# A change to a kernel

A Trainium2 kernel in raw Bass. Each change is traced through the code before it is run; then its result is given, and at the end why.

## The inputs

From the reference program:

~~~python
kernel_name = 'mk_recurrent_d1_jaxref_r8_9edaf7'
_drawn_inputs = setup_inputs
def setup_inputs(seed: int=0):
    np.random.seed(seed)
    _w = jnp.asarray
    def _L0_attn_setup():
        import jax, jax.numpy as jnp
        import numpy as np
        import math
        B, S, D = (1, 256, 512)
        H, KV, HD = (32, 8, 128)
        GROUPS = H // KV
        SYS_LEN, IMG_LEN = (35, 72)
        ENH, SUP = (1.5, 0.5)
        ROPE_BASE = 10000.0
        def _rope_cos_sin(seq_len, dtype):
            inv_freq = 1.0 / ROPE_BASE ** (jnp.arange(0, HD, 2, dtype=jnp.float32) / HD)
            pos = jnp.arange(seq_len, dtype=jnp.float32)
            freqs = pos[:, None] * inv_freq[None, :]
            emb = jnp.concatenate([freqs, freqs], axis=-1)
            return (jnp.cos(emb).astype(dtype), jnp.sin(emb).astype(dtype))
        def _rotate_half(x):
            x1, x2 = (x[..., :HD // 2], x[..., HD // 2:])
            return jnp.concatenate([-x2, x1], axis=-1)
        key = jax.random.key(seed)
        ks = jax.random.split(key, 5)
        scale = 0.02
        return {'hidden_states': jax.random.normal(ks[0], (B, S, D), dtype=jnp.float32), 'wq': jax.random.normal(ks[1], (H * HD, D), dtype=jnp.float32) * scale, 'wk': jax.random.normal(ks[2], (KV * HD, D), dtype=jnp.float32) * scale, 'wv': jax.random.normal(ks[3], (KV * HD, D), dtype=jnp.float32) * scale, 'wo': jax.random.normal(ks[4], (D, H * HD), dtype=jnp.float32) * scale}
    _L0_attn_in = _L0_attn_setup()
    def _L0_ffn_setup():
        import jax, jax.numpy as jnp
        import numpy as np
        LORA_SCALE = 16.0 / jnp.sqrt(16.0)
        TOP_K = 2
        key = jax.random.key(seed)
        k1, k2, k3, k4 = jax.random.split(key, 4)
        B_, S, D, O, E, R = (4, 256, 512, 512, 4, 16)
        x = jax.random.normal(k1, (B_, S, D), dtype=jnp.float32)
        router_w = jax.random.normal(k2, (E, D), dtype=jnp.float32) * 0.02
        A = jax.random.normal(k3, (E, R, D), dtype=jnp.float32) * 0.02
        B = jax.random.normal(k4, (O,), dtype=jnp.float32)
        B = jax.random.normal(k4, (E, O, R), dtype=jnp.float32) * 0.02
        return {'x': x, 'router_w': router_w, 'A': A, 'B': B}
    _L0_ffn_in = _L0_ffn_setup()
    _d = {'L0_attn_hidden_states': _L0_attn_in['hidden_states'], 'L0_attn_wq': _L0_attn_in['wq'], 'L0_attn_wk': _L0_attn_in['wk'], 'L0_attn_wv': _L0_attn_in['wv'], 'L0_attn_wo': _L0_attn_in['wo'], 'L0_ffn_router_w': _L0_ffn_in['router_w'], 'L0_ffn_A': _L0_ffn_in['A'], 'L0_ffn_B': _L0_ffn_in['B']}
    _x0 = _d['L0_attn_hidden_states']
    _d['L0_attn_hidden_states'] = jax.random.normal(jax.random.fold_in(jax.random.key(seed), 1), (8, 256, 512), dtype=_x0.dtype)
    del _x0
    return _d
def setup_inputs(seed=0):
    import zlib
    import numpy as np
    out = dict(_drawn_inputs(seed))
    spreads = {}
    factors = {'L0_attn_wq': 8.0,
     'L0_attn_wk': 8.0,
     'L0_attn_wv': 8.0,
     'L0_attn_wo': 8.0,
     'L0_ffn_router_w': 8.0,
     'L0_ffn_A': 8.0,
     'L0_ffn_B': 8.0}
    for name, (base, spread) in spreads.items():
        noise = np.random.default_rng([zlib.crc32(name.encode()), seed]).standard_normal(out[name].shape)
        drawn = base * np.exp(spread * noise) if base else spread * noise
        out[name] = jnp.asarray(drawn.astype(out[name].dtype))
    for name, factor in factors.items():
        out[name] = (out[name] * factor).astype(out[name].dtype)
    return out
~~~

## The kernel

This version passes the check below. Parts that the changes do not touch are left out, as marked.

~~~python
from contextlib import ExitStack
import numpy as np
import concourse.bass as bass
from concourse import mybir
F32 = mybir.dt.float32
F32R = mybir.dt.float32r
ALU = mybir.AluOpType
ACT = mybir.ActivationFunctionType
AX = mybir.AxisListType
P = 128
BATCHES, SEQ, DM = 8, 256, 512
HEADS, KV_HEADS, HD = 32, 8, 128
GROUP = HEADS // KV_HEADS
EXPERTS, RANK = 4, 16
# ... lines 15 to 18 left out
TOKENS = BATCHES * SEQ
TILES = TOKENS // P
BLOCK = 2 * SEQ
BLOCKS = TOKENS // BLOCK
BLOCK_TILES = BLOCK // P
UNITS = KV_HEADS * BLOCKS
# ... lines 25 to 28 left out
WK, WQ, WV, WO = 0, 1, 5, 6
CHUNKS = 10
AR = EXPERTS * RANK + EXPERTS
ER = EXPERTS * RANK
T_COSQ, T_SINQ, T_COSK, T_SINK, T_MASK, T_RATIO, T_IDENT = 0, 256, 512, 768, 1024, 1280, 1408
# ... lines 34 to 40 stand in the diff
LAST = UNITS - 1
def loop(eng, first, end, body):
    with eng.Fori(first, end) as i:
        body(i)
def build(nc, x, w_seq, a_r, b_t, tables, out):
# ... lines 46 to 49 left out
    with ctx:
# ... lines 51 to 86 left out
        v_hi = sb("v_hi", [P, BLOCK_TILES, HD], F32R)
        v_lo = sb("v_lo", [P, BLOCK_TILES, HD], F32R)
# ... lines 89 to 92 left out
        v_T = sb("v_T", [P, BLOCK])
# ... lines 94 to 107 left out
        ident = tab[:, T_IDENT:T_IDENT + P]
        bank_a = pb("bank_a", [P, 512])
        bank_b = pb("bank_b", [P, 512])
        pair = [pb("pair0", [P, 2, 512]), pb("pair1", [P, 2, 512])]
        pv_ps = pb("pv_ps", [P, 512])
        o_ps = pb("o_ps", [P, 512])
# ... lines 114 to 132 left out
        xlo_done = sem("xlo_done")
# ... lines 134 to 147 left out
        proj_done = [sem(f"proj_done_{k}") for k in KINDS + ["v"]]
# ... lines 149 to 151 left out
        cos_done = [sem(f"cos_done_{k}") for k in KINDS]
        sum_done = [sem(f"sum_done_{k}") for k in KINDS]
        qhi_done = [sem(f"qhi_done_{k}") for k in KINDS]
        q_ready = [sem(f"q_ready_{k}") for k in KINDS]
        vT_done = sem("vT_done")
        vhi_done = sem("vhi_done")
        v_ready = sem("v_ready")
# ... lines 159 to 165 left out
        probs_ready = sem("probs_ready")
        pT_ps = sem("pT_ps")
        pThi_done = sem("pThi_done")
        pT_ready = sem("pT_ready")
        pv_done = sem("pv_done")
        attnhi_done = sem("attnhi_done")
        attn_ready = sem("attn_ready")
        o_done = sem("o_done")
        y_added = sem("y_added")
# ... lines 175 to 178 left out
        X_FIRST = 2 * BLOCK_TILES
        SIDE_X = TILES - X_FIRST
        THROUGH = ("x", "ar", "mt", "gt", "d")
        steps = [("x", t) for t in range(X_FIRST, TILES)]
        for b in range(BLOCKS):
            steps += [("ar", b), ("mt", b)]
# ... lines 185 to 201 stand in the diff
            if uses > SIDE_X:
                eng.wait_ge(side_out, uses - SIDE_X)
            elif uses:
                eng.wait_ge(xlo_done, X_FIRST + uses)
        silu_at = {i: before + 1 - SIDE_X for what, i, before in side_plan.values() if what == "d"}
        last_d = max(at for at, (what, _, _) in side_plan.items() if what == "d")
# ... lines 208 to 210 left out
        def is_unit(u, n):
            return isinstance(u, int) and u == n
        def value(eng, v):
            return v if isinstance(v, int) else eng.snap(v)
# ... lines 215 to 221 stand in the diff
                sp.dma_start(x_sb[:, t, :], x_t[t, :, :]).then_inc(x0_in[t], 16)
            for c in range(len(landing)):
                sp.dma_start(landing[c], w_seq[c, :, :]).then_inc(land_in[c], 16)
            for b in range(1, BLOCKS):
# ... lines 226 to 231 left out
            def load_chunk(g, c):
                before = (c - 2) % CHUNKS
# ... lines 234 to 269 left out
        def _(pool):
# ... lines 271 to 274 left out
            def inverse_std(b, t=None):
                s = slice(BLOCK_TILES * b, BLOCK_TILES * (b + 1)) if t is None else slice(t, t + 1)
                n = BLOCK_TILES if t is None else 1
                pool.wait_ge(vareps_done, BLOCK_TILES + b if t is None else t + 1)
                nc.gpsimd.tensor_tensor(rstd[:, s], meanvar[:, s, 1], minus_half[:, 0:n], ALU.pow).then_inc(rstd_done, 1)
# ... lines 280 to 287 left out
            def first_low(c):
                pool.wait_ge(whi_done, c + 1)
                nc.gpsimd.tensor_tensor(w_lo[:, c, :], landing[c], w_hi[:, c, :].bitcast(F32), ALU.subtract)\
                    .then_inc(w_ready[c], 1)
# ... lines 292 to 297 left out
            def add_residual(t, s):
                y = y_sum[:, t, :]
                pool.wait_ge(y_gated, t + 1)
                nc.gpsimd.tensor_tensor(y, y, xg[s][0], ALU.add).then_inc(y_final, 1)
            for t in range(BLOCK_TILES):
                inverse_std(0, t)
            for c in range(WQ + 2):
                first_low(c)
            inverse_std(1)
# ... lines 307 to 377 stand in the diff
                    mm = nc.tensor.matmul(dst, w(a, c), xs[:, c, bass.ds(x0, BLOCK)], start=(c == 0 and n == 0),
                                          stop=(c == DC - 1 and n == 2))
            return mm
        def turn_x(t, bank):
            nc.tensor.wait_ge(norm_done, t + 1)
            for c in range(DC):
                mm = nc.tensor.transpose(bank[:, c * P:(c + 1) * P], x_sb[:, t, c * P:(c + 1) * P], ident)
            mm.then_inc(xpose_done, 1)
        def pe_side(u, j, p):
            side = side_at(u, j, p)
            if side is None:
                return
            pe = nc.tensor
# ... lines 391 to 397 stand in the diff
            t0 = BLOCK_TILES * i
            if what == "x":
                if before == 0:
                    pe.wait_ge(xlo_done, X_FIRST)
# ... lines 402 to 407 left out
            elif what == "mt":
                for t in range(BLOCK_TILES):
                    mm = nc.tensor.transpose(o_ps[:, AR * t:AR * (t + 1)], mid_T[:, t * P:(t + 1) * P],
                                             ident[0:AR, 0:AR])
                mm.then_inc(side_ps, 1)
            elif what == "gt":
# ... lines 414 to 416 left out
                for t in range(BLOCK_TILES):
                    mm = nc.tensor.transpose(o_ps[0:ER, t * P:(t + 1) * P], mid[:, t0 + t, 0:ER], ident)
                mm.then_inc(side_ps, 1)
# ... lines 420 to 423 left out
        def project(kind, bank, chunk, x0, weights):
            nc.tensor.wait_ge(w_ready[chunk], weights)
            three_pass(bank[:, :], lambda w, c: (w_hi, w_lo)[w][:, chunk, c * P:(c + 1) * P], x0)\
# ... lines 427 to 433 stand in the diff
            k0, k1 = slice(SEQ * b, SEQ * b + P), slice(SEQ * b, SEQ * b + SEQ)
            late = slice(SEQ * b + P, SEQ * b + SEQ)
            for h in range(2):
# ... lines 437 to 440 left out
                for n, (a, k) in enumerate(((q_hi, k_hi), (q_hi, k_lo), (q_lo, k_hi))):
                    mm = nc.tensor.matmul(ps[:, h, 2 * P:], a[:, head, late], k[:, k1], start=(n == 0), stop=(n == 2))
            mm.then_inc(scores_done, 1)
        def turn_probs(j):
            ps = pair[j % 2]
            for h in range(2):
                for s in range(ROWS // P):
                    mm = nc.tensor.transpose(ps[:, h, s * P:(s + 1) * P], probs[:, j % 2, h, s * P:(s + 1) * P], ident)
            mm.then_inc(pT_ps, 1)
        def prob_value(j):
# ... lines 451 to 454 left out
            for i, (dst, v, kb, p, c) in enumerate(parts):
                mm = nc.tensor.matmul(dst, v[:, 2 * b + kb, :], p[:, :, c:c + (P if kb else SEQ)], start=(i == 0), stop=(i == 5))
            mm.then_inc(pv_done, 1)
        def output_heads(b, t, bank, heads, weights=None):
            rows = slice(SEQ * b + P * t, SEQ * b + P * (t + 1))
            for h in heads:
                if weights is not None:
                    nc.tensor.wait_ge(w_ready[WO + h], weights)
                for i, (a, w) in enumerate(((attn_hi, w_hi), (attn_hi, w_lo), (attn_lo, w_hi))):
# ... lines 464 to 532 stand in the diff
            def keep_clock(columns, times):
                for _ in range(times):
                    nc.tensor.matmul(o_ps[:, 0:columns], ident, tab[:, 0:columns], start=True, stop=True)
# ... lines 536 to 539 left out
            keep_clock(512, 1)
            pe.wait_ge(xlo_done, BLOCK_TILES)
            project(K, bank_a, WK, 0, 1)
# ... lines 543 to 571 stand in the diff
                output_heads(1, t, (bank_a, bank_b)[t], range(0, 2))
            pe.wait_ge(attn_ready, n)
            for t in range(2):
                output_heads(1, t, (bank_a, bank_b)[t], range(2, GROUP)).then_inc(o_done, 1)
        def x_high(t, bank):
            nc.scalar.wait_ge(xpose_done, t + 1)
            nc.scalar.activation(xT_hi[:, :, t * P:(t + 1) * P], bank.rearrange("p (c t) -> p c t", c=DC),
                                 ACT.Copy).then_inc(xhi_done, 1)
        def store_silu(t):
            nc.scalar.wait_ge(side_out, silu_at[t])
            nc.scalar.dma_start(g_dram[t, :, :], silu[:, t % 2, :]).then_inc(gate_out[t % 2], 16)
        def act_side(u, j, p):
# ... lines 584 to 617 left out
        def q_high(kind, count, used):
            act = nc.scalar
            act.wait_ge(sum_done[kind], count)
            if used is not None:
                act.wait_ge(scores_done, used)
            nc.scalar.activation(q_hi[:, kind - H0, :], cosx[:, BUF[kind], :], ACT.Copy).then_inc(qhi_done[kind], 1)
        def k_high(count, used):
            act = nc.scalar
            act.wait_ge(sum_done[K], count)
            if used is not None:
                act.wait_ge(scores_done, used)
            nc.scalar.activation(k_hi, k_full[:, :], ACT.Copy).then_inc(qhi_done[K], 1)
        def copy_vT(count, before_count):
            act = nc.scalar
# ... lines 632 to 644 stand in the diff
            nc.scalar.activation(probs[:, j % 2, :, 0:P], pair[j % 2][:, :, P:2 * P], ACT.Copy).then_inc(hilo_done, 1)
        def exponents(j, done):
            act = nc.scalar
            act.wait_ge(masked_done, done)
# ... lines 649 to 655 left out
        def normalise_rows(j, done):
# ... lines 657 to 664 left out
        def rows_high(j, done, before):
            act = nc.scalar
            act.wait_ge(pT_ps, done)
            if before is not None:
                act.wait_ge(pv_done, before)
            nc.scalar.activation(pT_hi[:, :, :], pair[j % 2][:, :, 0:ROWS], ACT.Copy).then_inc(pThi_done, 1)
        def attn_high(j, done, old):
            act = nc.scalar
            act.wait_ge(pv_done, done)
            if old is not None:
                act.wait_ge(o_done, old)
# ... lines 676 to 723 stand in the diff
            nc.scalar.dma_start(bT, b_t).then_inc(bT_in, 16)
            def first_high(c):
                nc.scalar.wait_ge(land_in[c], 16)
                nc.scalar.activation(w_hi[:, c, :], landing[c], ACT.Copy).then_inc(whi_done, 1)
            for t in range(BLOCK_TILES - 1):
                x_high(t, first_banks[t])
            first_high(WK)
            x_high(BLOCK_TILES - 1, first_banks[BLOCK_TILES - 1])
# ... lines 732 to 763 stand in the diff
            for t in tiles:
                ins = nc.vector.bn_stats(stats[:, t % BLOCK_TILES, :], x_sb[:, t, :])
            ins.then_inc(stat_done, 1)
            dve.wait_ge(stat_done, count)
# ... lines 768 to 778 left out
        def block_statistics(b):
            nc.vector.wait_ge(x_in[b], 16)
            statistics(range(BLOCK_TILES * b, BLOCK_TILES * (b + 1)), BLOCK_TILES + b)
        def block_normalise(b):
            normalise(range(BLOCK_TILES * b, BLOCK_TILES * (b + 1)), BLOCK_TILES + b)
# ... lines 784 to 857 left out
        def cos_product(kind, bank, count, old=None, old_count=None):
# ... lines 859 to 866 left out
        def rotate(kind, count):
# ... lines 868 to 872 left out
        def q_low(kind, count):
            nc.vector.wait_ge(qhi_done[kind], count)
            h = kind - H0
            nc.vector.tensor_tensor(q_lo[:, h, :], cosx[:, BUF[kind], :], q_hi[:, h, :].bitcast(F32), ALU.subtract)\
                .then_inc(q_ready[kind], 1)
        def k_low(count):
            nc.vector.wait_ge(qhi_done[K], count)
# ... lines 880 to 886 stand in the diff
            s = (slice(None), slice(2 * (j % 2), 2 * (j % 2) + 2), slice(SEQ * (j // 2), SEQ * (j // 2 + 1)))
            nc.vector.tensor_tensor(attn_lo[s], pv_ps[:, :].rearrange("p (h q) -> p h q", h=2),
                                    attn_hi[s].bitcast(F32), ALU.subtract).then_inc(attn_ready, 1)
        def rows_low(j, done):
            nc.vector.wait_ge(pThi_done, done)
            nc.vector.tensor_tensor(pT_lo[:, :, :], pair[j % 2][:, :, 0:ROWS], pT_hi[:, :, :].bitcast(F32),
                                    ALU.subtract).then_inc(pT_ready, 1)
        def mask_rows(j, done):
# ... lines 895 to 914 left out
        def row_inverse(done):
            nc.vector.wait_ge(exp_done, done)
            nc.vector.reciprocal(row_inv[:, :], row_sum[:, :]).then_inc(inv_done, 1)
        def add_tile(tile, done, start=False, final=None, bank=o_ps, xg_set=None, tail=False):
# ... lines 919 to 924 left out
            nc.vector.tensor_tensor(y, bank[:, :], y, ALU.add).then_inc(y_added, 1)
            if final is None:
                return
            dve.wait_ge(y_added, done)
            dve.wait_ge(xg_in[xg_set], value(dve, 32 * (final // 2 + 1)) if xg_set < 2 else 32)
            nc.vector.tensor_tensor(y, y, xg[xg_set][1], ALU.mult).then_inc(y_gated, 1)
            if tail:
# ... lines 932 to 995 stand in the diff
                dve.wait_ge(x0_in[t], 16)
                statistics([t], t + 1)
                if t > 0:
# ... lines 999 to 1004 left out
            cos_product(K, bank_a, 1)
            block_normalise(1)
            cos_product(H0, bank_b, 1)
# ... lines 1008 to 1036 stand in the diff
                add_tile(t, n - 1 + i, final=t, bank=(bank_a, bank_b)[i], xg_set=2 * i, tail=True)
def kernel(**inputs):
    import concourse.bacc as bacc
# ... lines 1040 to 1047 left out
    ar = np.concatenate([np.asarray(inputs["L0_ffn_A"]).reshape(EXPERTS * RANK, DM),
# ... lines 1049 to 1070 left out
~~~

## The check

Each version is built for the chip and then run in the instruction-level simulator with its race detector on. The run must end, and the outputs must be finite and agree with the reference within bounds. A version can fail by a data race, a semaphore race, a deadlock, NaN or inf, wrong values, a read of memory that it has not written, or a refusal by the build. The simulator fills memory that was never written with NaN and refuses most reads of bytes that still belong to an earlier tile. The race detector takes semaphore waits and drains, with what follows from them, as order. Queue order serves between TensorE's matmuls and transposes, except in the row-tile case below; on another engine it does not order a compute instruction's write after an earlier compute instruction's read, whatever the distance. It also counts as data races, when nothing orders them, two engines on one PSUM bank and 32-partition quadrant, reads included; two matmuls from different row tiles of one tiling mode into one bank and quadrant; and two Pool instructions in which different Q7 cores both read or both write the same 16 partitions, the cores being counted from each operand's start partition. A wait on an engine's compute instruction covers its earlier compute instructions. Most reads of SBUF or PSUM bytes last written under another tensor's name are refused, padding included.

## Change 1, to the kernel above

~~~diff
--- before.py
+++ after.py
@@ -34,7 +34,7 @@
 T_COLS = 1536
 K, H0, H1, H2, H3 = range(5)
 KINDS = ["k", "h0", "h1", "h2", "h3"]
-BUF = {K: 0, H0: 1, H1: 0, H2: 1, H3: 0}
+BUF = {K: 0, H0: 1, H1: 1, H2: 0, H3: 1}
 V = 5
 WRITTEN = 7
 FINAL = UNITS - BLOCKS
@@ -185,17 +185,17 @@
         steps += [("route", 0), ("exp", 0), ("route", 1)]
         for b in range(BLOCKS):
             steps += [("gt", b)] + [("d", BLOCK_TILES * b + t) for t in range(BLOCK_TILES)]
-        places = [(0, 1, 3), (0, 2, 0), (0, 2, 3), (0, 3, 0), (0, 3, 3), (1, 0, 0), (1, 0, 3), (1, 1, 0)]
-        places += [(1, 2, 3), (1, 3, 0), (1, 3, 3), (2, 0, 0), (2, 0, 3), (2, 1, 0), (2, 1, 3), (2, 2, 0)]
-        places += [(2, 2, 1), (2, 2, 2), (2, 2, 3)]
-        later = [(u, j, p) for u in range(2, WRITTEN) for j in range(4) for p in (0, 3)]
-        places += [at for at in later if at >= (2, 3, 0)][:20]
+        free = [(u, j, p) for u in range(WRITTEN) for j in (1, 2) for p in range(4)]
+        places = [at for at in free if at <= (0, 2, 1)] + [(1, 1, 0), (1, 1, 1)]
+        places += [at for at in free if at >= (1, 2, 1) and at[2] != 3][:len(steps) - len(places)]
         assert len(places) == len(steps)
         side_plan, through_ps = {}, 0
         for place, (what, i) in zip(places, steps):
             side_plan[place] = (what, i, through_ps)
             through_ps += what in THROUGH
-        assert all(at < (3, 2, 0) for at, (what, _, _) in side_plan.items() if what in ("x", "ar", "mt", "route", "exp"))
+        assert all(at < (3, 3, 0) for at, (what, _, _) in side_plan.items() if what in ("x", "ar", "mt", "route", "exp"))
+        assert all(at < (0, 2, 2) for at, (what, i, _) in side_plan.items() if what == "x" and i < X_FIRST + BLOCK_TILES)
+        assert all(at < (1, 2, 2) for at, (what, _, _) in side_plan.items() if what == "x")
         def side_uses(u, j, p):
             return sum(1 for at, (what, _, _) in side_plan.items() if at < (u, j, p) and what in THROUGH)
         def wait_side(eng, uses):
@@ -215,7 +215,7 @@
         def slots(eng, u):
             return {c: value(eng, 4 * u + c) for c in range(-2, 8)}
         def units(eng, u):
-            return [value(eng, u + c) if c else u for c in range(3)]
+            return [value(eng, u + c) if c else u for c in range(4)]
         @block.sync
         def _(sp):
             for t in range(BLOCK_TILES):
@@ -307,71 +307,70 @@
             first_low(WQ + 2)
             pool.wait_ge(tables_in, 16)
             sin_product(K, 1)
+            first_low(WV)
+            sin_product(H0, 1)
             first_low(WQ + 3)
-            sin_product(H0, 1)
-            first_low(WV)
             sin_product(H1, 1)
             sin_product(H2, 1)
             sin_product(H3, 1)
+            sin_product(H0, 2)
+            inverse_std(2)
+            sin_product(K, 2)
             def group(g, g_next):
                 first = is_unit(g, 0)
                 u0 = value(pool, 4 * g)
+                old = None if g_next is None else value(pool, u0 + 4)
                 for i in range(BLOCKS):
-                    last = g_next is None and i == BLOCKS - 1
-                    ahead = None if last else value(pool, u0 + i + 2)
-                    used = None if last else value(pool, u0 + i + 2)
-                    for j in range(4):
-                        if g_next is None and 4 * i + j > 2:
-                            add_residual(4 * i + j - 3, (4 * i + j - 3) % 2)
-                        if j == 0 and not last:
-                            sin_product(K, ahead)
-                        if j == 0 and i == 0 and first:
-                            inverse_std(2)
-                        if j == 1:
-                            if i == 0 and not first:
-                                pool.wait_ge(o_done, value(pool, 4 * u0))
-                                split(g, WO)
-                            if not last:
-                                sin_product(H0, ahead)
-                            if i == 0 and not first:
-                                split(g, WO + 1)
-                            if not last:
-                                sin_product(H1, ahead)
-                            if i == 0 and first:
-                                inverse_std(3)
-                                split(g, WO)
-                                split(g, WO + 1)
-                        if j == 2:
-                            if i == 0:
-                                split(g, WO + 2)
-                            if not last:
-                                sin_product(H2, ahead)
-                            if i == 0:
-                                split(g, WO + 3)
-                            if not last:
-                                sin_product(H3, ahead)
-                        if g_next is None:
-                            continue
-                        if (i, j) == (2, 1):
-                            pool.wait_ge(proj_done[K], used)
-                            split(g_next, WK)
-                            pool.wait_ge(proj_done[H0], used)
-                            split(g_next, WQ)
-                        elif (i, j) == (2, 2):
-                            pool.wait_ge(proj_done[H1], used)
-                            split(g_next, WQ + 1)
-                        elif (i, j) == (2, 3):
-                            pool.wait_ge(proj_done[H2], used)
-                            split(g_next, WQ + 2)
-                            pool.wait_ge(proj_done[H3], used)
-                            split(g_next, WQ + 3)
-                        elif (i, j) == (3, 0):
-                            pool.wait_ge(proj_done[V], value(pool, u0 + i + 1))
-                            split(g_next, WV)
+                    c2 = None if g_next is None and i == 3 else value(pool, u0 + i + 2)
+                    c3 = None if g_next is None and i >= 2 else value(pool, u0 + i + 3)
+                    if g_next is not None and i == 2:
+                        split(g_next, WQ)
+                    if g_next is None and i > 0:
+                        add_residual(4 * i - 2, 0)
+                        add_residual(4 * i - 1, 1)
+                    if i == 0:
+                        if not first:
+                            pool.wait_ge(o_done, value(pool, 4 * u0))
+                        if first:
+                            inverse_std(3)
+                        split(g, WO)
+                        split(g, WO + 1)
+                    if c2 is not None:
+                        sin_product(H1, c2)
+                    if i == 0:
+                        split(g, WO + 2)
+                    if c2 is not None:
+                        sin_product(H2, c2)
+                    if i == 0:
+                        split(g, WO + 3)
+                    if c2 is not None:
+                        sin_product(H3, c2)
+                    if g_next is not None and i == 2:
+                        pool.wait_ge(proj_done[H1], old)
+                        split(g_next, WQ + 1)
+                    if c3 is not None:
+                        sin_product(K, c3)
+                    if c3 is not None:
+                        sin_product(H0, c3)
+                    if g_next is not None and i == 1:
+                        pool.wait_ge(proj_done[K], old)
+                        split(g_next, WK)
+                        pool.wait_ge(proj_done[H0], old)
+                    if g_next is not None and i == 2:
+                        pool.wait_ge(proj_done[H2], old)
+                        split(g_next, WQ + 2)
+                        pool.wait_ge(proj_done[H3], old)
+                        split(g_next, WQ + 3)
+                        pool.wait_ge(proj_done[V], old)
+                        split(g_next, WV)
+                    if g_next is None:
+                        add_residual(4 * i, 0)
+                        if i < 3:
+                            add_residual(4 * i + 1, 1)
             group(0, 1)
             loop(pool, 1, KV_HEADS - 1, lambda g: group(g, pool.snap(g + 1)))
             group(KV_HEADS - 1, None)
-            add_residual(TILES - 3, (TILES - 3) % 2)
+            add_residual(TILES - 3, 1)
         def three_pass(dst, w, x0):
             for c in range(DC):
                 for n, (a, xs) in enumerate(((0, xT_hi), (0, xT_lo), (1, xT_hi))):
@@ -391,7 +390,7 @@
             what, i, before = side
             if what not in THROUGH:
                 return
-            tiles = max(0, 4 * u + j - 2 + (p == 3))
+            tiles = 4 * u
             if tiles:
                 pe.wait_ge(y_added, tiles)
             wait_side(pe, before)
@@ -427,7 +426,7 @@
                 .then_inc(proj_done[kind], 1)
         def turn_v():
             for t in range(BLOCK_TILES):
-                mm = nc.tensor.transpose(bank_b[:, t * P:(t + 1) * P], v_T[:, t * P:(t + 1) * P], ident)
+                mm = nc.tensor.transpose(bank_a[:, t * P:(t + 1) * P], v_T[:, t * P:(t + 1) * P], ident)
             mm.then_inc(vt_ps, 1)
         def scores(j):
             b, hp, ps = j // 2, j % 2, pair[j % 2]
@@ -464,69 +463,98 @@
                     mm = nc.tensor.matmul(bank[:, :], a[:, h, rows], w[:, WO + h, :], start=(h == 0 and i == 0),
                                           stop=(h == GROUP - 1 and i == 2))
             return mm
+        def bank_free(kind, count):
+            nc.tensor.wait_ge(cos_done[kind], count)
+        def next_scores(j, done, kinds, count):
+            nc.tensor.wait_ge(pT_ready, done)
+            for kind in kinds:
+                nc.tensor.wait_ge(q_ready[kind], count)
+            scores(j)
+        def output_tile(b, t, attn, before, weights=None, uses=0):
+            pe = nc.tensor
+            if uses:
+                wait_side(pe, uses)
+            pe.wait_ge(attn_ready, attn)
+            if before is not None:
+                pe.wait_ge(y_added, before)
+            output_heads(b, t, o_ps, range(GROUP), weights=weights).then_inc(o_done, 1)
         def pe_unit(u):
             pe = nc.tensor
-            last = is_unit(u, LAST)
-            c0, c1, c2 = units(pe, u)
+            first, last, ahead = is_unit(u, 0), is_unit(u, LAST), not (is_unit(u, LAST) or is_unit(u, LAST - 1))
+            c0, c1, c2, c3 = units(pe, u)
             n4 = slots(pe, u)
-            x_next = value(pe, ((u + 1) % BLOCKS) * BLOCK)
-            w_own = value(pe, u // BLOCKS + 1)
-            w_next = value(pe, (u + 1) // BLOCKS + 1)
-            for j in range(4):
-                n = n4[j]
-                pe.wait_ge(probs_ready, n4[j + 1])
-                turn_probs(j)
-                pe_side(u, j, 0)
-                if not last:
-                    if j == 0:
-                        if isinstance(u, int) and u < BLOCKS - 1:
-                            pe.wait_ge(xlo_done, BLOCK_TILES * (u + 2))
-                        pe.wait_ge(cos_done[H3], c1)
-                        project(K, bank_a, WK, x_next, w_next)
-                    elif j == 1:
-                        pe.wait_ge(cos_done[K], c2)
-                        project(H1, bank_a, WQ + 1, x_next, w_next)
-                    elif j == 2:
-                        pe.wait_ge(cos_done[H1], c2)
-                        project(H3, bank_a, WQ + 3, x_next, w_next)
-                    else:
-                        pe.wait_ge(cos_done[H2], c2)
-                        project(V, bank_b, WV, x_next, w_next)
-                pe_side(u, j, 1)
-                pe.wait_ge(pT_ready, n4[j + 1])
-                if j < 2 or not last:
-                    if j == 2:
-                        for kind in (K, H0, H1):
-                            pe.wait_ge(q_ready[kind], c2)
-                    elif j == 3:
-                        for kind in (H2, H3):
-                            pe.wait_ge(q_ready[kind], c2)
-                    scores((j + 2) % 4)
-                if j == 0:
-                    pe.wait_ge(v_ready, c1)
-                if not (is_unit(u, 0) and j == 0):
-                    pe.wait_ge(attn_ready, n)
-                prob_value(j)
-                pe_side(u, j, 2)
-                if not (is_unit(u, 0) and j < 2):
-                    if isinstance(u, int) and u < WRITTEN:
-                        wait_side(pe, side_uses(u, j, 3))
-                    b, t = ((j - 2) % 4) // 2, j % 2
-                    pe.wait_ge(attn_ready, n4[j - t])
-                    if not (is_unit(u, 0) and j == 2):
-                        pe.wait_ge(y_added, n4[j - 2])
-                    output_heads(b, t, o_ps, range(GROUP), weights=w_own if j == 2 else None).then_inc(o_done, 1)
-                if not last:
-                    if j == 0:
-                        pe.wait_ge(v_ready, c1)
-                        project(H0, bank_b, WQ, x_next, w_next)
-                    elif j == 1:
-                        pe.wait_ge(cos_done[H0], c2)
-                        project(H2, bank_b, WQ + 2, x_next, w_next)
-                    elif j == 3:
-                        pe.wait_ge(vT_done, c2)
-                        turn_v()
-                pe_side(u, j, 3)
+            x_1 = value(pe, ((u + 1) % BLOCKS) * BLOCK)
+            x_2 = value(pe, ((u + 2) % BLOCKS) * BLOCK)
+            w_0 = value(pe, u // BLOCKS + 1)
+            w_1 = value(pe, (u + 1) // BLOCKS + 1)
+            w_2 = value(pe, (u + 2) // BLOCKS + 1)
+            uses = (lambda j: side_uses(u, j, 0)) if isinstance(u, int) and u < WRITTEN else (lambda j: 0)
+            pe.wait_ge(probs_ready, n4[1])
+            turn_probs(0)
+            if not first:
+                output_tile(1, 0, n4[0], n4[-2], uses=uses(0))
+            next_scores(2, n4[1], (), None)
+            pe.wait_ge(v_ready, c1)
+            if not first:
+                pe.wait_ge(attn_ready, n4[0])
+            prob_value(0)
+            if not first:
+                output_tile(1, 1, n4[0], n4[-1])
+            pe.wait_ge(probs_ready, n4[2])
+            turn_probs(1)
+            if not last:
+                bank_free(K, c2)
+                project(H1, bank_a, WQ + 1, x_1, w_1)
+            pe_side(u, 1, 0)
+            next_scores(3, n4[2], (), None)
+            pe.wait_ge(attn_ready, n4[1])
+            prob_value(1)
+            pe_side(u, 1, 1)
+            if not last:
+                bank_free(H0, c2)
+                project(H2, bank_b, WQ + 2, x_1, w_1)
+            pe_side(u, 1, 2)
+            if not last:
+                bank_free(H1, c2)
+                project(V, bank_a, WV, x_1, w_1)
+            pe_side(u, 1, 3)
+            pe.wait_ge(probs_ready, n4[3])
+            turn_probs(2)
+            if not last:
+                bank_free(H2, c2)
+                project(H3, bank_b, WQ + 3, x_1, w_1)
+            pe_side(u, 2, 0)
+            if not last:
+                next_scores(0, n4[3], (K, H0, H1), c2)
+            pe.wait_ge(pT_ready, n4[3])
+            pe.wait_ge(attn_ready, n4[2])
+            prob_value(2)
+            pe_side(u, 2, 1)
+            if ahead:
+                if isinstance(u, int) and u < BLOCKS - 2:
+                    pe.wait_ge(xlo_done, BLOCK_TILES * (u + 3))
+                pe.wait_ge(vT_done, c2)
+                project(K, bank_a, WK, x_2, w_2)
+            pe_side(u, 2, 2)
+            if ahead:
+                bank_free(H3, c2)
+                project(H0, bank_b, WQ, x_2, w_2)
+            pe_side(u, 2, 3)
+            pe.wait_ge(probs_ready, n4[4])
+            turn_probs(3)
+            output_tile(0, 0, n4[2], None if first else n4[0], weights=w_0, uses=uses(3))
+            if not last:
+                next_scores(1, n4[4], (H2, H3), c2)
+            pe.wait_ge(pT_ready, n4[4])
+            pe.wait_ge(attn_ready, n4[3])
+            prob_value(3)
+            if not last:
+                if ahead:
+                    bank_free(K, c3)
+                else:
+                    pe.wait_ge(vT_done, c2)
+                turn_v()
+            output_tile(0, 1, n4[2], n4[1])
         @block.tensor
         def _(pe):
             pe.wait_ge(tables_in, 16)
@@ -543,29 +571,33 @@
             project(H0, bank_b, WQ, 0, 1)
             project(H1, pv_ps, WQ + 1, 0, 1)
             project(H2, o_ps, WQ + 2, 0, 1)
-            pe.wait_ge(cos_done[K], 1)
-            project(H3, bank_a, WQ + 3, 0, 1)
+            bank_free(K, 1)
+            project(V, bank_a, WV, 0, 1)
             turn_x(4, first_banks[4])
             turn_x(5, first_banks[5])
-            pe.wait_ge(cos_done[H0], 1)
-            project(V, bank_b, WV, 0, 1)
+            bank_free(H0, 1)
+            project(H3, bank_b, WQ + 3, 0, 1)
             for kind in (K, H0, H1):
                 pe.wait_ge(q_ready[kind], 1)
             scores(0)
-            pe.wait_ge(cos_done[H1], 1)
+            bank_free(H1, 1)
             turn_x(6, first_banks[6])
-            pe.wait_ge(cos_done[H2], 1)
+            bank_free(H2, 1)
             turn_x(7, first_banks[7])
             pe.wait_ge(vT_done, 1)
             turn_v()
+            pe.wait_ge(xlo_done, X_FIRST)
+            bank_free(H3, 1)
+            project(H0, bank_b, WQ, BLOCK, 1)
             for kind in (H2, H3):
                 pe.wait_ge(q_ready[kind], 1)
-            pe.wait_ge(xlo_done, 6)
             scores(1)
-            pe.wait_ge(xlo_done, X_FIRST)
+            pe.wait_ge(v_ready, 1)
+            project(K, bank_a, WK, BLOCK, 1)
             for u in range(WRITTEN):
                 pe_unit(u)
-            loop(pe, WRITTEN, LAST, pe_unit)
+            loop(pe, WRITTEN, LAST - 1, pe_unit)
+            pe_unit(LAST - 1)
             pe_unit(LAST)
             n = 4 * UNITS
             for t in range(2):
@@ -632,13 +664,13 @@
             act.wait_ge(proj_done[V], count)
             if before_count is not None:
                 act.wait_ge(vt_ps, before_count)
-            nc.scalar.activation(v_T[:, :], bank_b[:, :], ACT.Copy).then_inc(vT_done, 1)
+            nc.scalar.activation(v_T[:, :], bank_a[:, :], ACT.Copy).then_inc(vT_done, 1)
         def v_high(count, used):
             act = nc.scalar
             act.wait_ge(vt_ps, count)
             if used is not None:
                 act.wait_ge(pv_done, used)
-            nc.scalar.activation(v_hi[:, :, :], bank_b[:, :].rearrange("p (k d) -> p k d", k=BLOCK_TILES),
+            nc.scalar.activation(v_hi[:, :, :], bank_a[:, :].rearrange("p (k d) -> p k d", k=BLOCK_TILES),
                                  ACT.Copy).then_inc(vhi_done, 1)
         def low_scores(j, done):
             nc.scalar.wait_ge(scores_done, done)
@@ -676,48 +708,65 @@
             nc.scalar.activation(attn_hi[:, 2 * (j % 2):2 * (j % 2) + 2, SEQ * (j // 2):SEQ * (j // 2 + 1)],
                                  pv_ps[:, :].rearrange("p (h q) -> p h q", h=2), ACT.Copy).then_inc(attnhi_done, 1)
         def act_unit(u):
-            first, last = is_unit(u, 0), is_unit(u, LAST)
-            c0, c1, c2 = units(nc.scalar, u)
+            first, last, ahead = is_unit(u, 0), is_unit(u, LAST), not (is_unit(u, LAST) or is_unit(u, LAST - 1))
+            c0, c1, c2, c3 = units(nc.scalar, u)
             n4 = slots(nc.scalar, u)
-            for j in range(4):
-                n = n4[j]
-                end = last and j == 3
-                if j == 0:
-                    v_high(c1, None if first else n4[0])
-                rows_high(j, n4[j + 1], None if first and j == 0 else n)
-                act_side(u, j, 0)
-                if j == 1 and not last:
-                    swap_halves(H0, bank_b, c2, H2, c1)
-                elif j == 2 and not last:
-                    swap_halves(H2, bank_b, c2, H0, c2)
-                    q_high(H1, c2, n4[3])
-                elif j == 3 and not last:
-                    q_high(H3, c2, n4[4])
-                if not end:
-                    exponents((j + 1) % 4, n4[j + 2])
-                if j == 0 and not last:
-                    swap_halves(K, bank_a, c2, H3, c1)
-                elif j == 1 and not last:
-                    swap_halves(H1, bank_a, c2, K, c2)
-                elif j == 2 and not last:
-                    swap_halves(H3, bank_a, c2, H1, c2)
-                elif j == 3 and not last:
-                    copy_vT(c2, c1)
-                act_side(u, j, 1)
-                if j < 2 or not last:
-                    low_scores((j + 2) % 4, n4[j + 3])
-                if j == 1 and not last:
-                    k_high(c2, n4[4])
-                    q_high(H0, c2, n4[3])
-                elif j == 2 and not last:
-                    q_high(H2, c2, n4[4])
-                if not end:
-                    normalise_rows((j + 1) % 4, n4[j + 2])
-                attn_high(j, n4[j + 1], None if first and j < 3 else n4[(-2, -2, 0, 0)[j]])
-                act_side(u, j, 2)
-                act_side(u, j, 3)
-                if is_unit(u, last_d[0]) and j == last_d[1]:
-                    store_silu(TILES - 1)
+            rows_high(0, n4[1], None if first else n4[0])
+            normalise_rows(1, n4[2])
+            low_scores(2, n4[3])
+            if not last:
+                q_high(H0, c2, n4[3])
+            attn_high(0, n4[1], None if first else n4[-2])
+            exponents(2, n4[3])
+            rows_high(1, n4[2], n4[1])
+            normalise_rows(2, n4[3])
+            if not last:
+                swap_halves(H1, bank_a, c2, H0, c2)
+            act_side(u, 1, 0)
+            low_scores(3, n4[4])
+            if not last:
+                k_high(c2, n4[4])
+            attn_high(1, n4[2], None if first else n4[-2])
+            act_side(u, 1, 1)
+            if not last:
+                q_high(H1, c2, n4[3])
+            exponents(3, n4[4])
+            if not last:
+                swap_halves(H2, bank_b, c2, K, c2)
+            act_side(u, 1, 2)
+            normalise_rows(3, n4[4])
+            if not last:
+                copy_vT(c2, c1)
+            act_side(u, 1, 3)
+            rows_high(2, n4[3], n4[2])
+            if not last:
+                q_high(H2, c2, n4[4])
+                swap_halves(H3, bank_b, c2, H1, c2)
+            act_side(u, 2, 0)
+            if not last:
+                low_scores(0, n4[5])
+            attn_high(2, n4[3], None if first else n4[0])
+            act_side(u, 2, 1)
+            if not last:
+                exponents(0, n4[5])
+                q_high(H3, c2, n4[4])
+            if ahead:
+                swap_halves(K, bank_a, c3, H2, c2)
+            act_side(u, 2, 2)
+            if not last:
+                normalise_rows(0, n4[5])
+            if ahead:
+                swap_halves(H0, bank_b, c3, H3, c2)
+            act_side(u, 2, 3)
+            rows_high(3, n4[4], n4[3])
+            if not last:
+                low_scores(1, n4[6])
+            attn_high(3, n4[4], None if first else n4[0])
+            if not last:
+                v_high(c2, n4[4])
+                exponents(1, n4[6])
+            if is_unit(u, last_d[0]):
+                store_silu(TILES - 1)
         @block.scalar
         def _(act):
             nc.scalar.dma_start(tab[:, :], tables).then_inc(tables_in, 16)
@@ -732,32 +781,37 @@
             for c in range(WQ, WQ + 3):
                 first_high(c)
             swap_halves(K, bank_a, 1, None, None)
+            first_high(WV)
+            swap_halves(H0, bank_b, 1, None, None)
             first_high(WQ + 3)
-            swap_halves(H0, bank_b, 1, None, None)
-            first_high(WV)
             k_high(1, None)
-            swap_halves(H1, pv_ps, 1, K, 1)
+            swap_halves(H1, pv_ps, 1, H0, 1)
             q_high(H0, 1, None)
-            swap_halves(H2, o_ps, 1, H0, 1)
+            swap_halves(H2, o_ps, 1, K, 1)
             q_high(H1, 1, None)
-            swap_halves(H3, bank_a, 1, H1, 1)
+            copy_vT(1, None)
             x_high(4, first_banks[4])
             x_high(5, first_banks[5])
+            swap_halves(H3, bank_b, 1, H1, 1)
             act.wait_ge(w_ready[WQ + 2], 1)
             act.wait_ge(w_ready[WQ + 3], 1)
             act.wait_ge(w_ready[WV], 1)
             low_scores(0, 1)
             q_high(H2, 1, None)
-            copy_vT(1, None)
             x_high(6, first_banks[6])
             x_high(7, first_banks[7])
+            v_high(1, None)
             q_high(H3, 1, None)
             exponents(0, 1)
+            swap_halves(H0, bank_b, 2, H3, 1)
             low_scores(1, 2)
             normalise_rows(0, 1)
+            swap_halves(K, bank_a, 2, H2, 1)
+            exponents(1, 2)
             for u in range(WRITTEN):
                 act_unit(u)
-            loop(act, WRITTEN, LAST, act_unit)
+            loop(act, WRITTEN, LAST - 1, act_unit)
+            act_unit(LAST - 1)
             act_unit(LAST)
         def statistics(tiles, count):
             dve = nc.vector
@@ -880,7 +934,7 @@
             nc.vector.tensor_tensor(k_lo, k_full[:, :], k_hi.bitcast(F32), ALU.subtract).then_inc(q_ready[K], 1)
         def v_low(count):
             nc.vector.wait_ge(vhi_done, count)
-            nc.vector.tensor_tensor(v_lo[:, :, :], bank_b[:, :].rearrange("p (k d) -> p k d", k=BLOCK_TILES),
+            nc.vector.tensor_tensor(v_lo[:, :, :], bank_a[:, :].rearrange("p (k d) -> p k d", k=BLOCK_TILES),
                                     v_hi[:, :, :].bitcast(F32), ALU.subtract).then_inc(v_ready, 1)
         def attn_low(j, done):
             nc.vector.wait_ge(attnhi_done, done)
@@ -932,64 +986,84 @@
                 dve.wait_ge(y_gated, final + 1)
                 dve.wait_ge(y_final, final)
                 nc.vector.tensor_tensor(y, y, xg[xg_set][0], ALU.add).then_inc(y_final, 1)
-        def dve_unit(u, final_from=4):
-            first, last = is_unit(u, 0), is_unit(u, LAST)
-            c0, c1, c2 = units(nc.vector, u)
+        def dve_unit(u):
+            first, last, ahead = is_unit(u, 0), is_unit(u, LAST), not (is_unit(u, LAST) or is_unit(u, LAST - 1))
+            c0, c1, c2, c3 = units(nc.vector, u)
             n4 = slots(nc.vector, u)
-            for j in range(4):
-                n = n4[j]
-                end = last and j == 3
-                if j == 0:
-                    v_low(c1)
-                rows_low(j, n4[j + 1])
-                dve_side(u, j, 0)
-                if j == 1 and not last:
-                    cos_product(H0, bank_b, c2, H2, c1)
-                elif j == 2 and not last:
-                    cos_product(H2, bank_b, c2, H0, c2)
-                    q_low(H1, c2)
-                elif j == 3 and not last:
-                    q_low(H3, c2)
-                if not end:
-                    row_inverse(n4[j + 2])
-                if j == 0 and not last:
-                    cos_product(K, bank_a, c2, H3, c1)
-                elif j == 1 and not last:
-                    rotate(H0, c2)
-                    cos_product(H1, bank_a, c2)
-                elif j == 2 and not last:
-                    rotate(H2, c2)
-                    cos_product(H3, bank_a, c2, H1, c2)
-                if first and j == 0:
-                    block_statistics(2)
-                elif first and j == 1:
-                    block_normalise(2)
-                    block_statistics(3)
-                elif first and j == 2:
-                    block_normalise(3)
-                if is_unit(u, 1) and j == 2:
-                    split_ar()
-                dve_side(u, j, 1)
-                if j < 2 or not last:
-                    mask_rows((j + 2) % 4, n4[j + 3])
-                if j == 0 and not last:
-                    rotate(K, c2)
-                elif j == 1 and not last:
-                    k_low(c2)
-                    q_low(H0, c2)
-                    rotate(H1, c2)
-                elif j == 2 and not last:
-                    q_low(H2, c2)
-                    rotate(H3, c2)
-                attn_low(j, n4[j + 1])
-                dve_side(u, j, 2)
-                if not (first and j < 2):
-                    final = None
-                    if j >= final_from:
-                        final = value(nc.vector, n4[j - 2] - 4 * FINAL)
-                    add_tile(value(nc.vector, (4 * u + j + TILES - 2) % TILES), n4[j - 1],
-                             start=isinstance(u, int) and 4 * u + j - 2 < TILES, final=final, xg_set=j % 2)
-                dve_side(u, j, 3)
+            closing = isinstance(u, int) and u >= FINAL
+            def tile_in(b, t):
+                k = 2 * b + t
+                back = 4 if b else 0
+                final = 4 * (u - FINAL) + k - back if closing and not (u == FINAL and b) else None
+                add_tile(value(nc.vector, (4 * u + k - back + TILES) % TILES), value(nc.vector, 4 * u + k + 1 - back),
+                         start=isinstance(u, int) and u - b < BLOCKS, final=final, xg_set=t)
+            rows_low(0, n4[1])
+            if not first:
+                tile_in(1, 0)
+            mask_rows(2, n4[3])
+            if not last:
+                q_low(H0, c2)
+            attn_low(0, n4[1])
+            if not first:
+                tile_in(1, 1)
+            if first:
+                block_normalise(2)
+                block_statistics(3)
+            row_inverse(n4[3])
+            rows_low(1, n4[2])
+            if not last:
+                cos_product(H1, bank_a, c2, H0, c2)
+            dve_side(u, 1, 0)
+            mask_rows(3, n4[4])
+            if not last:
+                rotate(H1, c2)
+                k_low(c2)
+            attn_low(1, n4[2])
+            dve_side(u, 1, 1)
+            if first:
+                block_normalise(3)
+            if not last:
+                q_low(H1, c2)
+                cos_product(H2, bank_b, c2)
+            dve_side(u, 1, 2)
+            row_inverse(n4[4])
+            if not last:
+                rotate(H2, c2)
+            dve_side(u, 1, 3)
+            if is_unit(u, 1):
+                split_ar()
+            rows_low(2, n4[3])
+            if not last:
+                q_low(H2, c2)
+                cos_product(H3, bank_b, c2, H1, c2)
+            dve_side(u, 2, 0)
+            if not last:
+                mask_rows(0, n4[5])
+                rotate(H3, c2)
+            attn_low(2, n4[3])
+            dve_side(u, 2, 1)
+            if not last:
+                row_inverse(n4[5])
+                q_low(H3, c2)
+            if ahead:
+                cos_product(K, bank_a, c3, H2, c2)
+            dve_side(u, 2, 2)
+            if ahead:
+                rotate(K, c3)
+                cos_product(H0, bank_b, c3, H3, c2)
+            dve_side(u, 2, 3)
+            rows_low(3, n4[4])
+            tile_in(0, 0)
+            if ahead:
+                rotate(H0, c3)
+            if not last:
+                mask_rows(1, n4[6])
+            attn_low(3, n4[4])
+            if not last:
+                v_low(c2)
+            tile_in(0, 1)
+            if not last:
+                row_inverse(n4[6])
         @block.vector
         def _(dve):
             for t in range(BLOCK_TILES):
@@ -1008,29 +1082,35 @@
             rotate(K, 1)
             k_low(1)
             rotate(H0, 1)
-            cos_product(H1, pv_ps, 1)
             q_low(H0, 1)
+            cos_product(H1, pv_ps, 1, H0, 1)
+            cos_product(H2, o_ps, 1)
             rotate(H1, 1)
-            cos_product(H2, o_ps, 1, H0, 1)
             q_low(H1, 1)
             rotate(H2, 1)
-            cos_product(H3, bank_a, 1, H1, 1)
             x_low(4, first_banks[4])
             x_low(5, first_banks[5])
+            cos_product(H3, bank_b, 1, H1, 1)
             mask_rows(0, 1)
             q_low(H2, 1)
-            rotate(H3, 1)
             x_low(6, first_banks[6])
             x_low(7, first_banks[7])
+            rotate(H3, 1)
+            v_low(1)
             q_low(H3, 1)
             row_inverse(1)
+            cos_product(H0, bank_b, 2, H3, 1)
             mask_rows(1, 2)
+            rotate(H0, 2)
+            block_statistics(2)
+            cos_product(K, bank_a, 2, H2, 1)
+            rotate(K, 2)
+            row_inverse(2)
             for u in range(WRITTEN):
                 dve_unit(u)
             loop(dve, WRITTEN, FINAL, dve_unit)
-            dve_unit(FINAL, final_from=2)
-            loop(dve, FINAL + 1, LAST, lambda u: dve_unit(u, final_from=0))
-            dve_unit(LAST, final_from=0)
+            for u in range(FINAL, UNITS):
+                dve_unit(u)
             n = 4 * UNITS
             for i in range(2):
                 t = TILES - 2 + i
~~~

### Trace

1. The hunks in order.
   - BUF: H1 to 1, H2 to 0, H3 to 1.
   - Side places restricted to j = 1 and 2; asserts changed.
   - `units` returns c3.
   - Pool: startup order, `group`, residual order.
   - `pe_side`: the tile count becomes 4u.
   - `turn_v`, `copy_vT`, `v_high` and `v_low` move to bank_a.
   - `pe_unit` is rewritten; K and H0 run two units ahead. PE startup changes and the loop ends at LAST-1.
   - `act_unit` and `dve_unit` are rewritten with their startups; the final tiles are unrolled.

2. Side table. There are 8 x steps, 8 ar/mt, 3 route/exp and 4+16 gt/d, 39 in all. Places up to (0,2,1) number 6, plus (1,1,0) and (1,1,1), giving 8 for x. Later places are 2 in unit 1 and 6 in each of units 2 to 6, so 32 exist and 31 are taken. The last d is at (6,2,1), and the route/exp steps sit at (3,1,0) to (3,1,2). Every assert holds.

3. Rotary buffers. Is any old occupant of cosx or the swap buffer missed? Buffer 1 goes H0, H1, H3, H0. Buffer 0 goes K, H2, K. The calls name `H1...H0,c2`, `H3...H1,c2`, `H0,c3...H3,c2` and `K,c3...H2,c2`. `cos_product(H2, bank_b, c2)` names none on DVE, but K leaves through k_full and rotate(K) ran a unit earlier, with later DVE semaphores waited in between; the ACT swap does name K. Startup follows the same chain with counts 1 and 2. The bodies are left out, but their arguments fit the new BUF map.

4. bank_a in a middle unit u=9, c2=11, c3=12. H1 waits cos_done[K]>=11, and v_ready>=10 was waited before prob_value(0), so the previous v_low is finished. V waits cos_done[H1]>=11. K waits vT_done>=11. turn_v waits cos_done[K]>=12. For bank_b, H2 waits H0>=11, H3 waits H2, and H0 waits H3. In unit 30 neither K nor H0 is projected and turn_v waits vT_done>=32. The tail writes bank_a after v_ready 32 and bank_b after q_ready[H3] 32. Every reuse has its wait.

5. k_full is now rewritten by rotate(K,c3) inside unit u. Can k_low(c2) still be reading? k_low waits k_high. q_low(H2,c2) follows k_low on DVE, and `cos_product(K, bank_a, c3, H2, c2)` names H2. A wait covers earlier instructions, so this closes. The H0/H1 q_hi buffers are overwritten after scores_done 4u+3. H2/H3 and k_hi wait for 4u+4, which is scores(3). These are the last readers.

6. Pair banks and softmax. scores(2), scores(3), next scores(0) and next scores(1) wait pT_ready 4u+1, 4u+2, 4u+3 and 4u+4, after rows_low of the same bank pair. row_sum and row_inv are single. ACT always runs normalise(j) before exponents(j+1), and DVE runs row_inverse(j) before mask_rows(j+1). At unit entry exponents(1) is done in startup or at the previous end, and row_inverse(2) also. The alternation survives. prob_value(0) and prob_value(1) rely on pT_ready waited in `next_scores`; 2 and 3 wait it explicitly.

7. Attention and v. attn_high(0/1) waits o_done 4u-2, the last (0,1) output of the prior unit. attn_high(2/3) waits o_done 4u. v_high(c2, 4u+4) waits the fourth prob_value, the last reader of v_hi. The tile order (1,0), (1,1), (0,0), (0,1) gives o_done 4u-1, 4u, 4u+1, 4u+2, and tile_in passes exactly these. The y_added waits are 4u-2, 4u-1, 4u and 4u+1. Sides need 4u, since no output lies between (1,1) and (0,0). The `uses(0)` and `uses(3)` waits drain sides before output.

8. Startup weights. ACT raises whi_done for WV as the fifth and WQ+3 as the sixth, while `first_low` waits c+1. first_low(WV) waits 6, so both highs exist; first_low(WQ+3) then asks 5 after that. ACT between them waits only for H0's projection, which PE issues before V. There is no cycle, and no low part reads early.

9. Startup cycles. PE's V needs that WV part, then H3 needs cos_done[H0]. ACT copies vT, takes x 4 and 5, then swaps H3; DVE runs the same order. turn_v precedes H0(2) and scores(1); v_high comes before q_high(H3), and v_low after rotate(H3), which needs only the swap and Pool. H0(2) waits xlo_done 8. Pool's inverse_std(2) waits block_statistics(2), which follows only rotate(H0,2), and sin_product(H0,2) precedes it. K(2) comes after v_ready 1. The queue advances. first_banks is left out; xlo_done 8 covers its earlier uses before scores(1) and project(H0).

10. Blocks 2 and 3. DVE normalises block 2 before side (0,1,0), and Pool's inverse_std(3) comes before sin_product(H1,2). Its producer block_statistics(3) comes before DVE needs that product. Normalise(3) is before (0,1,2), and tile 12 is at (0,2,0). K in unit 0 waits xlo_done 12, with tile 11 at (0,1,3). Unit 1 waits 16, with tile 15 at (1,1,1).

11. Weights for g=0. K and H0 counts 4 are projected in unit 1. Pool splits WK at i=1, waits H0, and splits WQ at i=2. Unit 2 projects K with w_2=2. H1, H2, H3 and V count 4 occur in unit 2 and their splits follow in i=2. The order is still 0 to 5, then 6 to 9, matching the two-deep loading suggested by `(c - 2) % CHUNKS`. WO waits o_done 4*u0, reached at unit start before H1. For g=7, c3 vanishes at i>=2 and c2 at i=3, matching PE's last two units.

12. In-unit cycle test. ACT and DVE both serve rows(1), H1, scores 3, attention 1, H2, rows(2), H3, scores 0, K, H0, rows(3) and scores 1 in PE's production order. q_high(H1) needs rotate(H1), which follows mask_rows(3), whose low_scores precedes on ACT. q_high(H3) likewise follows low_scores(0). No circular wait appears.

13. Closing tiles. Units 28 to 31 give finals 0,1; 2,3,4,5; 6,7,8,9; 10,11,12,13, with set t. Pool adds exactly those, 13 after the group, and the tail handles 14 and 15. At i=1 Pool waits y_gated 3, which DVE raises before it needs Pool's H1 product.

14. Forecast. The riskiest access is turn_v/K/H1 sharing bank_a, closed by `bank_free(K, c3)` and `pe.wait_ge(v_ready, c1)`. Remaining risk lies in unprinted SP code, landing aliases and the helper bodies. No printed line yields a fault, so a pass is expected.

Verdict before the run: it passes the check (chance of passing: 81 in 100).

### Result

The version passed the check. It also gave the right result on a Trainium2 chip.

## Why change 1 passed

A near version deadlocked:

~~~text
DeadlockException: Deadlock detected!
simulate(): machine quiescent with 13 timeline(s) still parked — deadlock:
  The program has branches, so an instruction said to be still to come may never run.
  Core 0: PE is stuck at I-6226 (FusedRegOps, just before kernel.py:377): w_ready0 (Sem141) is 8 and must be >= 9. Everything found on this core that adds to it has run; PL I-459 (TensorTensor, kernel.py:286) is the last in program order.
  Core 0: DVE is stuck at I-6077 (TensorTensor, kernel.py:944): pThi_done (Sem200) is 123 and must be >= 124. ACT I-4318 (Activation, kernel.py:701) adds 1 on each pass of its loop, and ACT is stuck in that loop at I-4417; 7 more instructions would add to i
~~~

From that version to this one:

~~~diff
--- before.py
+++ after.py
@@ -597,5 +597,6 @@
             for u in range(WRITTEN):
                 pe_unit(u)
-            loop(pe, WRITTEN, LAST, pe_unit)
+            loop(pe, WRITTEN, LAST - 1, pe_unit)
+            pe_unit(LAST - 1)
             pe_unit(LAST)
             n = 4 * UNITS
@@ -810,5 +811,6 @@
             for u in range(WRITTEN):
                 act_unit(u)
-            loop(act, WRITTEN, LAST, act_unit)
+            loop(act, WRITTEN, LAST - 1, act_unit)
+            act_unit(LAST - 1)
             act_unit(LAST)
         def statistics(tiles, count):
~~~

`pe_unit` now projects K and H0 two units ahead, guarded by `ahead`. That guard uses `is_unit`, which is true only for a Python integer. Inside a `Fori` body u is symbolic, so `ahead` is always true there. With UNITS = 32 and LAST = 31, unit 30 must not project for a unit 32. `loop(pe, WRITTEN, LAST - 1, pe_unit)` followed by `pe_unit(LAST - 1)` makes u the integer 30; ACT has the same pair of lines.

The near version ran unit 30 inside the loop. There w_2 = (30 + 2) // 4 + 1 = 9, so `project(K, bank_a, WK, x_2, w_2)` waited for the ninth set of WK. Pool has only eight groups, and the message gives `w_ready0` as 8 with 9 needed.

DVE was already unrolled from FINAL = 28, so it skipped the look-ahead and reached `rows_low(3, n4[4])`, which needs 4·30 + 4 = 124. ACT, still in its loop, likely stood at `swap_halves(K, bank_a, c3, H2, c2)`, ahead of the `rows_high(3, ...)` that would raise `pThi_done` from 123.

The deciding rule comes from the code: `is_unit` cannot recognise a loop register. The message confirms the counts.

The trace in hindsight. The forecast was right. Steps 4 and 11 came nearest to the real risk: unit 30 projects neither K nor H0, and Pool's c3 and c2 vanish to match the last two units. Step 1 noted that the loop ends at LAST-1, but no step said why a symbolic u would leave `ahead` true, or computed the ninth weight set. Step 14 ranked bank_a sharing as the riskiest instead. Recounts agree: 39 side steps, 31 of 32 later places, last d at (6,2,1), whi_done 5 and 6, finals 0 to 13. Steps 3, 9 and 11 leaned in part on left-out bodies, `first_banks` and the chunk loader. The pass settles those doubts for the simulator, and the chip run gave the right result.

To carry over. When a software pipeline looks one unit further ahead and its guard tests for a Python integer, check that every unit where the guard must be false is peeled out of the dynamic loop on each engine. Compute the first out-of-range wait, here weight set 9 of 8.
